# A change to a kernel

A Trainium2 kernel in raw Bass for eight cores. Each change is traced through the code before it is run; then its result is given, and at the end why.

## The inputs

From the reference program:

~~~python
kernel_name = 'mk_adaln_attn_ffn_d1_seqx_r4_4f79ca'
~~~

The reference program's inputs, by name, type and shape, before any split over the cores:

~~~text
x: float32 [8, 512, 256]
cond_256: float32 [8, 64]
L0_cond_Wq: float32 [256, 256]
L0_cond_Wk: float32 [256, 256]
L0_cond_Wv: float32 [256, 256]
L0_cond_Wo: float32 [256, 256]
L0_cond_g1w: float32 [256, 64]
L0_cond_g1b: float32 [256]
L0_cond_b1w: float32 [256, 64]
L0_cond_b1b: float32 [256]
L0_cond_g2w: float32 [256, 64]
L0_cond_g2b: float32 [256]
L0_cond_b2w: float32 [256, 64]
L0_cond_b2b: float32 [256]
L0_cond_gate_w: float32 [1024, 256]
L0_cond_hid_w: float32 [1024, 256]
L0_cond_out_w: float32 [256, 1024]
L0_attn_Wq: float32 [256, 256]
L0_attn_Wk: float32 [256, 256]
L0_attn_Wv: float32 [256, 256]
L0_attn_Wo: float32 [256, 256]
L0_attn_bo: float32 [256]
L0_cond2_q_right: float32 [4, 64]
L0_cond2_spectral_gate: float32 [1, 1, 1, 64]
L0_ffn_w_qr: float32 [4, 256]
L0_ffn_w_kvr: float32 [4, 256]
L0_ffn_w_q: float32 [4, 512, 256]
L0_ffn_w_kv: float32 [4, 1024, 256]
L0_ffn_w_out: float32 [4, 256, 512]
L0_ffn_null_kv: float32 [2, 4, 8, 1, 64]
L0_ffn_null_token: float32 [1, 1, 256]
~~~

## The kernel

This version passes the check below. Parts that the changes do not touch are left out, as marked.

~~~python
from contextlib import ExitStack
import numpy as np
import concourse.bass as bass
from concourse import mybir
F32 = mybir.dt.float32
F32R = mybir.dt.float32r
BF16 = mybir.dt.bfloat16
ALU = mybir.AluOpType
ACT = mybir.ActivationFunctionType
AX = mybir.AxisListType.X
P = 128
NCORES = 8
NB, L, D = 1, 512, 256
NT, ND = L // P, D // P
H, DH = 16, 16
STRIP = 32
HG = H * STRIP // P
HID = 4 * D
NM = HID // P
NLOC, NLIN = 4, 12
LH = NLIN // 2
LW = LH * DH
# ... lines 23 to 25 left out
G, NQ, NK = 4, 256, 128
FH, FD = 8, 64
# ... lines 28 to 44 left out
WB, WB_N = columns([("lq", ND * P), ("lk", ND * P), ("lin", ND * 2 * NLIN * DH), ("wv", ND * D),
                    ("wo_loc", D), ("wo_lin", 2 * D)])
# ... lines 47 to 53 stand in the diff
CR, CR_N = columns([("iota", NQ), ("part", 2), ("after", L), ("from_end", P), ("tile_ends", NT)])
END_ROWS = 3
def phase_dense(nc, t, dr):
    with ExitStack() as ctx:
        ps, co, x1, lcol = t["ps"], t["co"], t["x1"], t["logits"]
        stack_q, x1T, rot = t["stack_q"], t["x1T"], t["rot"]
        NG = H // 4
        NPAIR = H // 2
        def kept(name, shape, dt=F32):
            return ctx.enter_context(nc.sbuf_tensor(name, shape, dt))
        def bank(k, n=1):
            return ps[:, k * BANK:(k + n) * BANK]
        def halves(ap):
            return ap.rearrange("p (a n) -> p a n", a=2)
        def const(name):
            return co[:, CO[name][0]:CO[name][1]]
        ident = const("ident")
# ... lines 71 to 78 left out
        with ExitStack() as gate_hid:
            mlp_hi, mlp_lo = ([gate_hid.enter_context(nc.sbuf_tensor(f"{name}_{part}", [P, ND * HID], F32R))
# ... lines 81 to 83 left out
        for name, parts_ in (("down_hi", mlp_hi), ("down_lo", mlp_lo)):
# ... lines 85 to 91 left out
        wc = kept("wc", [P, ND, 2 * G])
        causal_b = kept("causal_b", [P, P], BF16)
        all_b = kept("all_b", [P, P], BF16)
        ident_b = kept("ident_b", [P, P], BF16)
        kmask = kept("kmask", [LW, 2 * NU, LH])
        with ExitStack() as first:
            def early(name, shape, dt=F32):
                return first.enter_context(nc.sbuf_tensor(name, shape, dt))
            heads_t = early("heads_t", [P, NG // 2, L])
            wa = early("wa", [P, WA_N])
            stack_k = early("stack_k", [P, NPAIR, L], F32R)
            va = early("va", [P, NT, H, STRIP])
# ... lines 104 to 110 stand in the diff
                qk_hi, qk_lo = (parts.enter_context(nc.sbuf_tensor(name, [P, 4, L], F32R))
                                for name in ("qk_hi", "qk_lo"))
                sel = parts.enter_context(nc.sbuf_tensor("sel", [P, 4, 4, P], F32R))
            p_t = early("p_t", [P, 2, 4, L])
        def late(name, shape, dt=F32):
            return ctx.enter_context(nc.sbuf_tensor(name, shape, dt))
# ... lines 117 to 145 left out
        (gate_hi, gate_lo), (hid_hi, hid_lo), (down_hi, down_lo) = mlp(0, ND), mlp(1, ND), mlp(2, NM)
        blq, blk, blin, bwv = (tuple(w(part, WB, n, ND) for part in (wb_hi, wb_lo)) for n in ("lq", "lk", "lin", "wv"))
# ... lines 148 to 150 left out
        sel_raw = const("sel").rearrange("p (s n) -> p s n", s=4)
# ... lines 152 to 155 left out
        ms, msn, inv, ms_b, msn_b, inv_b, half = (part(NT) for _ in range(7))
        gb = part(4 * ND)
        rec_tok = part(8 * NT)
        lneg, lden, lrec = (part(2 * NV) for _ in range(3))
        qmx, qsum, qrec = (part(NT * NLIN) for _ in range(3))
        ks, krec = part(2 * NU)[0:LW, :], part(2 * NU)[0:LW, :]
# ... lines 162 to 173 stand in the diff
            "qn_ready", "ctx_ps", "ctx_read", "ctx_ready", "ql_ps", "ql_ready", "lin_out_ps", "linT_ready",
# ... lines 175 to 179 left out
        def need(eng, name, value):
# ... lines 181 to 191 stand in the diff
            return 2 * (v // 4) + v % 2
        def local_half(h, half):
# ... lines 194 to 201 stand in the diff
            sp.dma_start(x1[:, :, :], dr["x"][0].rearrange("(t p) d -> p t d", p=P)).then_inc(s["x_loaded"], 16)
            sp.dma_start(co[:, 0:CO_NORM], dr["co"][:, 0:CO_NORM]).then_inc(s["consts"], 16)
            sp.dma_start(cw[:, 0:2 * ND, :], dr["cw"][:, 0:2 * ND, :]).then_inc(s["consts"], 16)
# ... lines 205 to 231 left out
        def _(pool):
# ... lines 233 to 236 left out
            def inverse(norm, mean_eps, out):
                pool.wait_ge(s["norm_steps"], 2 * norm + 1)
                pool.tensor_tensor(out, mean_eps, half, ALU.pow).then_inc(s["norm_steps"], 1)
# ... lines 240 to 250 left out
            pool.wait_ge(s["mlp_lo"], 3)
            pool.wait_ge(s["wb_loaded"], 48)
            pool.tensor_copy(wb_hi, wb_raw[:, :]).then_inc(s["wb_parts"], 1)
# ... lines 254 to 259 stand in the diff
            for n in range(2 * ND):
                k, p = n // 2, slice(64 * (n % 2), 64 * (n % 2) + 64)
# ... lines 262 to 264 left out
                pool.tensor_tensor(rot[p, k, :].rearrange("p (o c) -> p o c", o=4), columns_,
                                   coef[p, 2, :, n:n + 1].to_broadcast([64, 4, 64]), ALU.mult).then_inc(s["rot_ready"], 1)
                pool.wait_ge(s["rot_ready"], 2 * n + 1)
# ... lines 268 to 274 stand in the diff
                pool.tensor_tensor(x1[:, k, :], x1[:, k, :], bo[:, :], ALU.add).then_inc(s["bias_added"], 1)
# ... lines 276 to 297 left out
        def _(act):
# ... lines 299 to 314 left out
            def values_a(c):
# ... lines 316 to 318 left out
                for odd in range(2):
                    act.activation(va[:, 2 * c:2 * c + 2, :, :].rearrange("p t (g o j) d -> p (t g) o j d", g=2, o=2)
                                   [:, :, odd, :, DH * odd:DH * odd + DH],
                                   bank(7).rearrange("p (t o j d) -> p t o j d", t=4, o=2, j=4)[:, :, odd, :, :],
                                   ACT.Copy).then_inc(s["va_ready"], 1)
            def maxima_row(g):
# ... lines 325 to 342 stand in the diff
                act.activation(tg[:, m % 2, :], bank(2 + m % 2), ACT.Tanh, scale=0.5).then_inc(s["tg_ready"], 1)
# ... lines 344 to 363 left out
            squares_of(0, x1, hn_a, ms)
            scaled(0, x1, hn_a, inv)
            act.wait_ge(s["hn"], 2)
# ... lines 367 to 373 stand in the diff
            stacked(0)
# ... lines 375 to 380 left out
                stacked(pair)
# ... lines 382 to 396 stand in the diff
            for d in range(ND):
# ... lines 398 to 420 left out
            act.activation(lqT[:, :], bank(2), ACT.Copy, scale=DH ** -0.5).then_inc(s["lqk_ready"], 1)
            def linear_keys(u):
                act.wait_ge(s["lin_ps"], u + 1)
                k_ps = bank(4 + u)[:, NLIN * DH:2 * NLIN * DH]
# ... lines 425 to 430 stand in the diff
                linear_keys(u)
# ... lines 432 to 451 left out
        def _(pe):
# ... lines 453 to 463 left out
            def keep_warm(n, b, idle=stack_k[:, 0, :]):
                for _ in range(n):
                    pe.matmul(bank(b), idle[:, 0:P], idle, start=True, stop=True)
# ... lines 467 to 472 left out
            def select(pair):
# ... lines 474 to 478 left out
                for part, src in enumerate((qk_hi, qk_lo)):
                    for o in range(2):
                        at = (strip + 2 * o) % 4
                        rows = slice(64 * (at // 2), 64 * (at // 2) + 64)
# ... lines 483 to 485 left out
            def values_a(k):
                if k == 0:
                    pe.wait_ge(s["w_rest"], 48)
                if k == 2:
                    pe.wait_ge(s["va_ready"], 2)
                for d in range(ND):
                    last = pe.matmul(bank(7)[:, (k % 2) * D:(k % 2 + 1) * D], hT_a[:, d, k * P:(k + 1) * P], wv[:, d, :],
# ... lines 493 to 503 stand in the diff
                pe.wait_ge(s["smax"], 4 * NT * (g + 1))
                if g == 0:
                    pe.wait_ge(s["va_ready"], 4)
                else:
                    pe.wait_ge(s["mrow_ready"], g)
# ... lines 509 to 567 stand in the diff
                    if pair and k % 2:
                        last.then_inc(s["ao_ps"], 1)
            def routing_weights():
                pe.wait_ge(s["rot_ready"], 4 * ND)
# ... lines 572 to 581 stand in the diff
            def low_products(out, weights, cols):
# ... lines 583 to 602 stand in the diff
                low_products(*gate).then_inc(s["gate_ps"], 1)
                need(pe, "sg_done", m - 1)
                for k in range(ND):
                    high_products(*hidden, k)
                low_products(*hidden).then_inc(s["hid_ps"], 1)
            def null_values():
# ... lines 609 to 612 left out
                for e in range(NE):
                    for g in range(G):
                        last = pe.matmul(bank(0)[STRIP * g:STRIP * (g + 1), 0:D],
# ... lines 616 to 624 stand in the diff
                pe.wait_ge(s["g_lo"], m + 1)
                for d in range(ND):
                    cols = slice(d * P, (d + 1) * P)
                    terms = ((gT_hi, down_hi), (gT_hi, down_lo), (gT_lo, down_hi))
                    for n, (x, wt) in enumerate(terms):
                        last = pe.matmul(bank(6 + d), wt[:, m, cols], x[:, m % 2, :], start=False,
                                         stop=(m == NM - 1 and n == 2), skip_group_check=True)
                    if d == ND - 1 or m == NM - 1:
                        last.then_inc(s["down_ps"], 1)
# ... lines 634 to 734 left out
            work = [((select, 1),), ((values_a, 0),), ((values_a, 1),), ((select, 2),), ((values_a, 2),),
                    ((values_a, 3), (select, 3)), ((select, 4),), ((select, 5),), ((maxima, 0),), ((select, 6),),
# ... lines 737 to 783 stand in the diff
            pe.wait_ge(s["wb_parts"], 2)
            def summed(out, products):
                for n, (x, wt) in enumerate(products):
                    last = pe.matmul(out, x, wt, start=(n == 0), stop=(n == len(products) - 1))
                return last
# ... lines 789 to 799 left out
            def by_token(tile, weights):
                hi, lo = weights
                cols = slice(tile * P, (tile + 1) * P)
# ... lines 803 to 809 stand in the diff
                for h in range(2):
                    last = summed(bank(c)[:, h * D:(h + 1) * D], by_token(2 * c + h, bwv))
# ... lines 812 to 832 left out
# ... lines 833 to 838 stand in the diff
                                     skip_group_check=True)
            last.then_inc(s["lg_ps"], 1)
        @block.vector
        def _(dve):
            n_link = [0]
            def link(ins):
                n_link[0] += 1
                ins.then_inc(s["link"], 1)
                dve.wait_ge(s["link"], n_link[0])
# ... lines 848 to 856 left out
            def maxima(u):
                pair, c, e = unit(u)
                column = 4 * (pair // 2) + 2 * e + pair % 2
                dve.wait_ge(s["s_ps"], u + 1)
                dve.tensor_reduce(mtok[:, c, column:column + 1], bank(score_bank(u)), AX, ALU.max).then_inc(s["smax"], 1)
            def last_maxima_row():
                dve.wait_ge(s["m_ps"], NG)
                dve.wait_ge(s["mrow_back"], 32 * (NG - 1))
# ... lines 865 to 901 stand in the diff
                link(dve.tensor_reduce(nrm[:, 0:1], squares[:, 0:NCORES], AX, ALU.add))
# ... lines 903 to 908 stand in the diff
                link(dve.tensor_tensor(rrot, rrot, const("sign"), ALU.mult))
# ... lines 910 to 914 left out
                for m, (table, src) in enumerate(((left, lrot), (right, rrot))):
                    for a in range(4):
                        for b in range(4):
# ... lines 918 to 923 stand in the diff
                                           coef[:, 1, k:k + 1, :].to_broadcast([P, 4, 4]), ALU.mult))
                    if k:
                        add = dve.tensor_tensor(coef[:, 2, :, :], coef[:, 2, :, :], coef[:, 3, :, :], ALU.add)
                        if k < 3:
# ... lines 928 to 944 stand in the diff
                dve.scalar_tensor_tensor(gT[:, m % 2, :], tg[:, m % 2, :], 1.0, bank(2 + m % 2),
                                         ALU.add, ALU.mult).then_inc(s["tg2_ready"], 1)
# ... lines 947 to 1004 left out
            def gains(cols):
                link(dve.tensor_tensor(cw_cond[:, cols, :], cw[:, cols, :],
                                       const("cond")[:, None, :].to_broadcast([P, 2 * ND, COND]), ALU.mult))
                link(dve.tensor_reduce(gb[:, cols], cw_cond[:, cols, :], AX, ALU.add))
                link(dve.tensor_tensor(gb[:, cols], gb[:, cols], const("cb")[:, cols], ALU.add))
            dve.wait_ge(s["consts"], 32)
# ... lines 1011 to 1016 stand in the diff
                if u == 2:
                    low_part(3)
                maxima(u)
# ... lines 1020 to 1051 stand in the diff
            scale_shift("b", 0, 4, hT, 0)
# ... lines 1053 to 1058 left out
            for m in range(NM):
# ... lines 1060 to 1065 stand in the diff
                dve.tensor_tensor(hTb_lo[:, d, :], bank(6 + d), hTb_hi[:, d, :].bitcast(F32), ALU.subtract)\
                    .then_inc(s["hTb_low"], 1)
# ... lines 1068 to 1112 left out
def phase_routed(nc, t, dr):
    with ExitStack() as ctx:
        def sb(name, shape, dt=F32):
            return ctx.enter_context(nc.sbuf_tensor(name, shape, dt))
        ps, co, x1, logits = t["ps"], t["co"], t["x1"], t["logits"]
# ... lines 1118 to 1164 left out
        def const(name):
            if name in CR:
                return cr[:, CR[name][0]:CR[name][1]]
            return co[:, CO[name][0]:CO[name][1]]
        def bank(k, n=1):
            return ps[:, k * BANK:(k + n) * BANK]
        def halves(ap):
            return ap.rearrange("p (a n) -> p a n", a=2)
        ident = const("ident")
# ... lines 1174 to 1192 left out
        def need(eng, name, value):
            if value > 0:
                eng.wait_ge(s[name], value)
# ... lines 1196 to 1298 left out
            def exps(n, u):
                act.wait_ge(s["fneg_ready"], n * 4 + u + 1)
                if u == 0:
                    need(act, "pT_ps", n * 4)
                    need(act, "pn_ps", n)
                for a in range(4):
                    h, c = 4 * (u % 2) + a, 4 * u + a
                    act.activation(p[:, u // 2, h, :],
                                   bank(2 * (u % 2) + a // 2)[:, (a % 2) * S1:(a % 2 + 1) * S1],
                                   ACT.Exp, bias=fneg[:, c:c + 1],
                                   accum_out=fden[:, c:c + 1]).then_inc(s["exp_done"], 1)
# ... lines 1310 to 1381 left out
            def keep_warm(n, b):
                for _ in range(n):
                    pe.matmul(bank(b), w_hi[:, 0, 0:P], w_hi[:, 0, 0:BANK], start=True, stop=True)
# ... lines 1385 to 1501 left out
            def weigh(n):
                for c in range(2):
                    pe.wait_ge(s["pT_ready"], n * 4 + 3 + c)
                    if c == 0:
                        if n < G - 1:
                            pe.wait_ge(s["score_ready"], n + 2)
                        pe.wait_ge(s["v_ready"], n + 1)
                    else:
                        pe.wait_ge(s["v_ready"], n + 1 if n == G - 1 else n + 2)
                    for b in range(2):
                        for hh in range(2):
                            h = 2 * (2 * c + b) + hh
                            last = pe.matmul(bank(5 - c)[64 * hh:64 * hh + 64, b * NQ:(b + 1) * NQ],
                                             v[:, n % 2, h * FD:(h + 1) * FD], pT[:, h, :], start=True, stop=True)
                    last.then_inc(s["o_ps"], 1)
# ... lines 1517 to 1641 left out
            def link(ins):
                n_link[0] += 1
                ins.then_inc(s["link"], 1)
                dve.wait_ge(s["link"], n_link[0])
# ... lines 1646 to 1662 left out
                    dve.tensor_scalar(hot_t[:, c, :], bank(0), const("part")[:, c:c + 1], None,
                                      ALU.is_equal).then_inc(s["hot_t"], 1)
# ... lines 1665 to 1687 left out
            def maxima(n, u):
                dve.wait_ge(s["s_ps"], n * 4 + u + 1)
                need(dve, "exp_done", n * 16 - 4 * (3 - u))
                dve.tensor_reduce(fneg[:, 4 * u:4 * u + 4].rearrange("p (a c) -> p a c", a=2),
                                  bank(2 * (u % 2), 2).rearrange("p (a n) -> p a n", a=2)[:, :, 0:2 * S1]
                                  .rearrange("p a (c n) -> p a c n", c=2), AX, ALU.max, negate=True)\
                    .then_inc(s["fneg_ready"], 1)
            def reciprocals(n, c):
                dve.wait_ge(s["exp_done"], n * 16 + 8 * c + 8)
                need(dve, "p_ready", n * 2 - 1 + c)
                dve.reciprocal(frec[:, FH * c:FH * c + FH], fden[:, FH * c:FH * c + FH])\
                    .then_inc(s["frec_link"], 1)
# ... lines 1700 to 1830 left out
        t["ps"] = ctx.enter_context(nc.psum_tensor("ps", [P, 8 * BANK], F32))
# ... lines 1832 to 1837 left out
            t["stack_q"] = first.enter_context(nc.sbuf_tensor("stack_q", [P, H // 2, L], F32R))
# ... lines 1839 to 1851 left out
def pack(cols, n, parts, lead=()):
# ... lines 1853 to 1857 left out
def kernel(**inputs):
# ... lines 1859 to 1876 left out
    spread = np.zeros((G, FH, FD, FH), np.float32)
# ... lines 1878 to 1881 left out
    wc = np.stack([pack(WC, WC_N, dict(
        wo=by_tile(r["w_out"][g].T), nk=by_tile(nk[g].reshape(E, 1)),
        nv=by_tile(np.tile(spread[g].reshape(E, FH), (1, 4))))) for g in range(G)])
    row, part = np.arange(P), np.arange(P)
    tri = row[None, :] > part[:, None]
    sel = np.zeros((P, 4, P), np.float32)
    minus = np.zeros((P, 1), np.float32)
    for e in range(2):
        minus[64 * e + MROW] = -1
        for d in range(DH):
            for kind, places in enumerate(((0, 1), (2,), (0, 2), (1,))):
                for at in places:
                    sel[DH * e + d::32, kind, 64 * e + PART_ROWS[at] + d] = 1
    cq = f["cond_256"]
# ... lines 1896 to 1902 stand in the diff
            sg=np.tile(f["L0_cond2_spectral_gate"].reshape(64, 1), (2, 1)),
            sign=np.tile(np.array([1, -1, -1, -1]), (P, 1)),
            nulls=-1.0 * (part[:, None] // FH % 4 == np.array([2, 1])),
            wr=by_tile(np.concatenate([r["w_qr"], r["w_kvr"]]).T),
            cb=np.concatenate([c[n].reshape(ND, P).T for n in ("g1b", "b1b", "g2b", "b2b")], axis=1),
            cond=np.tile(cq[core], (P, 1)), sel=sel.reshape(P, 4 * P), minus=minus,
                  strips=part[:, None] // STRIP == np.arange(4)))
# ... lines 1910 to 1925 left out
~~~

## The check

Each version is built for the chip and then run in the instruction-level simulator with its race detector on. The run must end, and the outputs must be finite and agree with the reference within bounds. A version can fail by a data race, a semaphore race, a deadlock, NaN or inf, wrong values, a read of memory that it has not written, or a refusal by the build. The simulator fills memory that was never written with NaN and refuses most reads of bytes that still belong to an earlier tile.

## Change 1, to the kernel above

~~~diff
--- before.py
+++ after.py
@@ -47,7 +47,7 @@
 WS, WS_N = columns([("wq", ND * E), ("wk", ND * E), ("wv", ND * E)])
 WC, WC_N = columns([("wo", NE * D), ("nk", NE), ("nv", NE * 4 * FH)])
 CO, CO_N = columns([("ident", P), ("cb", 4 * ND), ("cond", COND), ("strips", 4), ("minus", 1), ("sel", 4 * P),
-                    ("causal", P), ("all", P), ("odd", 2),
+                    ("causal", P), ("all", P),
                     ("cmask", 64), ("bmask", LH), ("qleft", NCORES), ("qright", 4), ("sg", 1),
                     ("sign", 4), ("nulls", 2), ("wr", ND * 2 * G)])
 CO_NORM, CO_FIRST = CO["cond"][1], CO["sel"][1]
@@ -104,7 +104,7 @@
             osb = early("osb", [P, 2, L])
             hn_a = early("hn_a", [P, NT, D])
             hT_a = early("hT_a", [P, ND, L])
-            rec_rows = hn_a[:, 0:2, :].rearrange("p t (k n) -> p (t k) n", n=P)
+            shares_tok = hn_a[:, :, :].rearrange("p (o t) (k n) -> p o (t k) n", o=2, n=P)
             mtok = early("mtok", [P, NT, H])
             mrow = early("mrow", [4, L], F32R)
             with ExitStack() as parts:
@@ -162,12 +162,12 @@
         nrm, lrot, rrot, squares = part(4), part(4), part(4), part(NCORES + 4)
         coef = tab[:, 0:64].rearrange("p (m a b) -> p m a b", m=4, a=4)
         s = {n: ctx.enter_context(nc.semaphore(n)) for n in (
-            "x_loaded", "consts", "w_first", "w_rest", "raw_loaded", "wb_loaded", "setup_pool", "sel_loaded", "spread_ps",
+            "x_loaded", "consts", "w_first", "w_rest", "raw_loaded", "wb_loaded", "setup_pool", "sel_loaded",
             "link", "squares", "norm_steps", "hn", "hn_act", "hTa_ps", "hTa_ready", "qk_ps", "hi_ready", "lo_ready",
             "sel_ps", "stack_ready", "v_ps", "va_ready", "s_ps", "smax", "m_ps", "mrow_ready", "mrow_back",
-            "st_ps", "exp_done", "pv_done", "osb_ready", "mixed", "den_ps", "den_read", "rspread_ready",
+            "st_ps", "exp_done", "pv_done", "osb_ready", "last_osb", "den_ps", "shares_done", "turned_back",
             "oT_ready", "ao_ps", "xm_ready", "mlp_hi", "mlp_lo", "rot_steps", "norms_inv", "rot_ready",
-            "wc_ps", "tables",
+            "tables",
             "wb_parts", "hTb_ps", "hTb_ready", "hTb_high", "hTb_low", "gate_ps", "hid_ps",
             "tg_ready", "tg2_ready", "sg_done", "g_hi", "g_lo", "down_ps", "yT_ready", "lqk_ps", "lqk_ready",
             "lin_ps", "k_parts", "lin_read", "lv_ps", "lv_ready", "ke_ready", "qe_ready", "qrec_ready", "kk_ready",
@@ -181,11 +181,10 @@
             if value > 0:
                 eng.wait_ge(s[name], value)
         UNITS, LEAD = NT * H, 24
-        DEN_BANKS = (7, 7, 1, 7)
+        ROUTING = 2 * NLIN * DH
         WARM = 14
+        LEAD_FILL, FILL = 12, 6
         STEPS = NT * NG
-        def units_in(step):
-            return range(min(LEAD + 4 * step, UNITS), min(LEAD + 4 * step + 4, UNITS))
         def unit(u):
             return u // (2 * NT), u % (2 * NT) // 2, u % 2 if u < LEAD else 1 - u % 2
         def local_head(v):
@@ -194,8 +193,15 @@
             return 4 * (h // 2) + 2 * half + h % 2
         def score_bank(u):
             return u % 3 if u < LEAD else u % 2
-        def exp_banks(step, b):
-            return 2 if b else 4
+        def exp_banks(h):
+            return 2 if h % 2 else 4
+        def weigh_bank(g, half):
+            return 1 if half and g == NG - 1 else 6
+        def half_cols(half):
+            return slice(half * 2 * P, (half + 1) * 2 * P)
+        def den_bank(g, half):
+            return 4 if g == NG - 1 and half else 7
+        BACK_BANKS, SUM_BANKS = ((0, 0), (5, 3)), (0, 2)
         block = ctx.enter_context(nc.Block())
         @block.sync
         def _(sp):
@@ -254,6 +260,7 @@
             pool.wait_ge(s["wb_parts"], 1)
             pool.tensor_tensor(wb_lo[:, :], wb_raw[:, :], wb_hi.bitcast(F32), ALU.subtract)\
                 .then_inc(s["wb_parts"], 1)
+            inverse(1, msn_b, inv_b)
             pool.wait_ge(s["rot_steps"], 2)
             pool.tensor_tensor(nrm[:, 2:4], nrm[:, 0:2], half[:, 0:2], ALU.pow).then_inc(s["norms_inv"], 1)
             pool.wait_ge(s["rot_steps"], 3)
@@ -268,7 +275,6 @@
                 pool.tensor_tensor(rot_t[p, k, :, :], columns_,
                                    coef[p, 2, n, :, None].to_broadcast([64, 4, 64]), ALU.mult).then_inc(s["rot_ready"], 1)
             pool.wait_ge(s["rot_ready"], 4 * ND)
-            inverse(1, msn_b, inv_b)
             pool.wait_ge(s["hTb_low"], ND)
             pool.memset(vb[:, :, :, :], 1.0).then_inc(s["setup_pool"], 1)
             for k in range(NT):
@@ -325,18 +331,25 @@
                 act.wait_ge(s["m_ps"], g + 1)
                 need(act, "mrow_back", 32 * g)
                 act.activation(mrow[:, :], bank(7)[0:4, :], ACT.Copy).then_inc(s["mrow_ready"], 1)
-            def exps(step, b):
-                act.wait_ge(s["st_ps"], 4 * step + 2 * b + 2)
+            def exps(h):
+                step, b = h // 2, h % 2
+                act.wait_ge(s["st_ps"], 2 * h + 2)
                 if step >= 2 and b == 0:
                     act.wait_ge(s["pv_done"], step - 1)
-                act.activation(p_t[:, step % 2, 2 * b:2 * b + 2, :], halves(bank(exp_banks(step, b), 2)), ACT.Exp, scale=0.25)\
+                act.activation(p_t[:, step % 2, 2 * b:2 * b + 2, :], halves(bank(exp_banks(h), 2)), ACT.Exp, scale=0.25)\
                     .then_inc(s["exp_done"], 1)
             def heads_out(g):
                 act.wait_ge(s["pv_done"], NT * (g + 1))
-                if g >= 2:
-                    act.wait_ge(s["den_ps"], 2)
-                    act.wait_ge(s["mixed"], 1)
                 act.activation(osb[:, g % 2, :], bank(6), ACT.Copy).then_inc(s["osb_ready"], 1)
+            def last_heads_out():
+                act.wait_ge(s["pv_done"], STEPS)
+                act.wait_ge(s["den_ps"], 2)
+                act.activation(osb[:, 1, half_cols(0)], bank(weigh_bank(NG - 1, 0))[:, half_cols(0)], ACT.Copy)\
+                    .then_inc(s["osb_ready"], 1)
+            def shares_back(half):
+                act.wait_ge(s["turned_back"], half + 2)
+                act.activation(heads_t[:, 1, half_cols(half)], bank(BACK_BANKS[1][half])[:, half_cols(half)], ACT.Copy)\
+                    .then_inc(s["oT_ready"], 1)
             def gate_tanh(m):
                 act.wait_ge(s["gate_ps"], m + 1)
                 need(act, "tg2_ready", m - 1)
@@ -367,7 +380,7 @@
             act.wait_ge(s["hTa_ps"], ND)
             act.activation(hT_a[:, 1, :], bank(5), ACT.Identity, scale=gb[:, 1:2], bias=gb[:, 3:4]).then_inc(s["hTa_ready"], 1)
             act.wait_ge(s["sel_loaded"], 16)
-            for strip in range(4):
+            for strip in (0, 2):
                 act.activation(sel[:, strip, :, :], sel_raw, ACT.Copy, scale=const("strips")[:, strip:strip + 1])
             for o in range(3):
                 high_part(o)
@@ -382,15 +395,15 @@
             maxima_row(0)
             for pair in range(6, NPAIR):
                 stacked(pair)
-            for step in range(STEPS):
-                g, kt = step // NT, step % NT
-                exps(step, 0)
-                if kt == 2 and g + 1 < NG - 1:
-                    maxima_row(g + 1)
-                exps(step, 1)
-                if kt == 0 and 0 < g < NG - 1:
-                    heads_out(g - 1)
-            heads_out(NG - 1)
+            for h in range(2 * STEPS):
+                exps(h)
+                if h in (3, 11):
+                    maxima_row(h // 8 + 1)
+                if h in (9, 17):
+                    heads_out(h // 8 - 1)
+            last_heads_out()
+            shares_back(0)
+            shares_back(1)
             act.wait_ge(s["xm_ready"], 1)
             squares_of(1, xm, hn_b, ms_b)
             scaled(1, xm, hn_b, inv_b)
@@ -425,6 +438,8 @@
                 act.activation(k_pos[:, u, :], k_ps, ACT.Relu)
                 act.activation(k_e[:, u, :], k_ps, ACT.Relu, scale=-1.0).then_inc(s["k_parts"], 1)
                 if u == NT - 1:
+                    act.activation(wc[:, :, :], bank(7)[:, ROUTING:ROUTING + 4 * G].rearrange("p (k n) -> p k n", k=ND), ACT.Copy)\
+                        .then_inc(s["tables"], 1)
                     act.wait_ge(s["k_parts"], NT)
                     act.activation(k_e[:, :, :], k_e[:, :, :], ACT.Exp, scale=-1.0).then_inc(s["ke_ready"], 1)
             for u in range(NT):
@@ -493,11 +508,13 @@
                                      start=(d == 0), stop=(d == ND - 1))
                 if k % 2:
                     last.then_inc(s["v_ps"], 1)
-            def scores(u):
+            def scores(u, filled=False):
                 pair, c, e = unit(u)
                 rows = slice(64 * e, 64 * e + 64)
                 pe.wait_ge(s["stack_ready"], 2 * (pair + 1))
                 need(pe, "smax", u - 2 if u < LEAD + 2 else u - 1)
+                if filled:
+                    keep_warm(1, score_bank(u))
                 pe.matmul(bank(score_bank(u)), stack_q[rows, pair, c * P:(c + 1) * P], stack_k[rows, pair, :],
                           start=True, stop=True).then_inc(s["s_ps"], 1)
             def maxima(g):
@@ -509,59 +526,60 @@
                 for k in range(NT):
                     last = pe.transpose(bank(7 if g < NG - 1 else 0)[0:4, k * P:(k + 1) * P], mtok[:, k, 4 * g:4 * g + 4], ident)
                 last.then_inc(s["m_ps"], 1)
-            def scores_less_max(step, j):
+            def scores_less_max(h):
+                step, b = h // 2, h % 2
                 g, kt = step // NT, step % NT
-                if kt == 0 and j == 0:
+                if kt == 0 and b == 0:
                     pe.wait_ge(s["mrow_back"], 32 * (g + 1))
-                h, b = 4 * g + j, j // 2
-                if j % 2 == 0:
-                    need(pe, "exp_done", 2 * step + b - 1)
-                if step == 0 and j == 0:
-                    pe.wait_ge(s["stack_ready"], 2 * NPAIR)
-                    pe.wait_ge(s["va_ready"], 4)
-                if step == 0 and b:
+                need(pe, "exp_done", h - 1)
+                if h == 1:
                     pe.wait_ge(s["smax"], LEAD)
-                rows = slice(64 * (h % 2), 64 * (h % 2) + 64)
-                pe.matmul(bank(exp_banks(step, b) + j % 2), stack_k[rows, h // 2, kt * P:(kt + 1) * P],
-                          stack_q[rows, h // 2, :], start=True, stop=True).then_inc(s["st_ps"], 1)
-            def weigh(step):
+                pair = 2 * g + b
+                for e in range(2):
+                    rows = slice(64 * e, 64 * e + 64)
+                    pe.matmul(bank(exp_banks(h) + e), stack_k[rows, pair, kt * P:(kt + 1) * P],
+                              stack_q[rows, pair, :], start=True, stop=True).then_inc(s["st_ps"], 1)
+            def weigh(step, half):
                 g, kt = step // NT, step % NT
                 pe.wait_ge(s["exp_done"], 2 * step + 2)
-                if step == 0:
-                    pe.wait_ge(s["va_ready"], 4)
-                if kt == 0 and g:
+                if kt == 0 and g and half == 0:
                     pe.wait_ge(s["osb_ready"], g)
+                if step == STEPS - NT and half:
+                    pe.wait_ge(s["smax"], UNITS)
+                cols = half_cols(half)
                 for j in range(4):
-                    last = pe.matmul(bank(6)[STRIP * j:STRIP * (j + 1), :],
-                                     va[:, kt, 4 * g + j, :], p_t[:, step % 2, j, :],
-                                     start=(kt == 0), stop=(kt == NT - 1))
-                last.then_inc(s["pv_done"], 1)
-            def turned_heads(g):
-                pe.wait_ge(s["osb_ready"], g + 1)
-                if g == 0:
-                    pe.wait_ge(s["mrow_ready"], NG - 1)
-                if g == 2:
-                    pe.wait_ge(s["smax"], UNITS)
+                    last = pe.matmul(bank(weigh_bank(g, half))[STRIP * j:STRIP * (j + 1), cols],
+                                     va[:, kt, 4 * g + j, :], p_t[:, step % 2, j, cols],
+                                     start=(kt == 0 and (half == 0 or g == NG - 1)), stop=(kt == NT - 1),
+                                     skip_group_check=True)
+                if half or step == STEPS - 1:
+                    last.then_inc(s["pv_done"], 1)
+            def turned_heads(g, tiles=range(NT)):
+                half = tiles[0] // 2
+                if half:
+                    pe.wait_ge(s["last_osb"], 1)
                 else:
-                    need(pe, "den_read", g)
-                if g == 3:
-                    pe.wait_ge(s["oT_ready"], 1)
-                for k in range(NT):
-                    last = pe.transpose(bank(DEN_BANKS[g])[:, k * P:(k + 1) * P], osb[:, g % 2, k * P:(k + 1) * P], ident)
+                    pe.wait_ge(s["osb_ready"], g + 1)
+                    if g == 0:
+                        pe.wait_ge(s["mrow_ready"], NG - 1)
+                    need(pe, "shares_done", g)
+                for k in tiles:
+                    last = pe.transpose(bank(den_bank(g, half))[:, k * P:(k + 1) * P], osb[:, g % 2, k * P:(k + 1) * P], ident)
                 last.then_inc(s["den_ps"], 1)
-            def spread(pair):
-                pe.wait_ge(s["rspread_ready"], pair + 1)
-                for k in range(NT):
-                    last = pe.transpose(bank(7)[:, k * P:(k + 1) * P], rec_rows[:, k, :], ident)
-                last.then_inc(s["spread_ps"], 1)
+            def shares_back(pair, tiles=range(NT)):
+                half = tiles[0] // 2
+                if pair == 0:
+                    pe.wait_ge(s["mrow_ready"], NG)
+                pe.wait_ge(s["shares_done"], 2 + 2 * pair + half)
+                for k in tiles:
+                    last = pe.transpose(bank(BACK_BANKS[pair][half])[:, k * P:(k + 1) * P], shares_tok[:, pair, k, :], ident)
+                last.then_inc(s["turned_back"], 1)
             def output_a(pair, tiles):
-                pe.wait_ge(s["oT_ready"], pair + 1)
+                pe.wait_ge(s["oT_ready"], 1 + pair * (1 + tiles[0] // 2))
                 if pair == 0:
                     pe.wait_ge(s["w_rest"], 48)
-                    pe.wait_ge(s["mrow_ready"], NG)
-                    pe.wait_ge(s["den_read"], 3)
                 for k in tiles:
-                    last = pe.matmul(bank(k // 2)[:, (k % 2) * D:(k % 2 + 1) * D],
+                    last = pe.matmul(bank(SUM_BANKS[k // 2])[:, (k % 2) * D:(k % 2 + 1) * D],
                                      heads_t[:, pair, k * P:(k + 1) * P], wo[:, pair, :],
                                      start=(pair == 0 and k % 2 == 0), stop=(pair == 1 and k % 2 == 1),
                                      skip_group_check=True)
@@ -572,10 +590,10 @@
                 wr = const("wr").rearrange("p (k n) -> p k n", k=ND)
                 for d in range(ND):
                     for k in range(ND):
-                        last = pe.matmul(bank(2)[:, d * 2 * G:(d + 1) * 2 * G],
+                        last = pe.matmul(bank(7)[:, ROUTING + d * 2 * G:ROUTING + (d + 1) * 2 * G],
                                          rot_t[:, k, :, :].rearrange("p i c -> p (i c)")[:, d * P:(d + 1) * P],
-                                         wr[:, k, :], start=(k == 0), stop=(k == ND - 1))
-                last.then_inc(s["wc_ps"], 1)
+                                         wr[:, k, :], start=False, stop=(k == ND - 1), skip_group_check=True)
+                return last
             def high_products(out, weights, cols, k):
                 for wt in weights:
                     pe.matmul(out, wt[:, k, cols], hTb_hi[:, k, :], start=(k == 0 and wt is weights[0]), stop=False)
@@ -583,20 +601,23 @@
                 for k in range(ND):
                     last = pe.matmul(out, weights[0][:, k, cols], hTb_lo[:, k, :], start=False, stop=(k == ND - 1))
                 return last
-            def gate_hidden(m):
+            def gate_parts(m):
                 cols = slice(m * P, (m + 1) * P)
-                gate, hidden = (bank(2 + m % 2), (gate_hi, gate_lo), cols), (bank(4 + m % 2), (hid_hi, hid_lo), cols)
-                if m == 0:
-                    pe.wait_ge(s["mlp_lo"], 3)
-                    pe.wait_ge(s["tables"], 1)
-                    for k in range(ND):
-                        pe.wait_ge(s["hTb_high"], k + 1)
-                        high_products(*gate, k)
-                        high_products(*hidden, k)
-                    pe.wait_ge(s["hTb_low"], ND)
+                return (bank(2 + m % 2), (gate_hi, gate_lo), cols), (bank(4 + m % 2), (hid_hi, hid_lo), cols)
+            def first_gate_hidden():
+                pe.wait_ge(s["mlp_lo"], 3)
+                for k in range(ND):
+                    pe.wait_ge(s["hTb_high"], k + 1)
+                    for m in range(2):
+                        for part in gate_parts(m):
+                            high_products(*part, k)
+                pe.wait_ge(s["hTb_low"], ND)
+                for m in range(2):
+                    gate, hidden = gate_parts(m)
                     low_products(*gate).then_inc(s["gate_ps"], 1)
                     low_products(*hidden).then_inc(s["hid_ps"], 1)
-                    return
+            def gate_hidden(m):
+                gate, hidden = gate_parts(m)
                 need(pe, "tg2_ready", m - 1)
                 for k in range(ND):
                     high_products(*gate, k)
@@ -616,9 +637,9 @@
                                          weights(g, "nv")[:, e, :],
                                          weights(g, "wo")[:, e, :], start=(e == 0), stop=(e == NE - 1))
                 last.then_inc(s["nvw_ps"], 1)
-            def residual():
+            def residual(tiles):
                 for d in range(ND):
-                    for k in range(NT):
+                    for k in tiles:
                         pe.matmul(bank(6 + d)[:, k * P:(k + 1) * P], xm[:, k, d * P:(d + 1) * P], ident,
                                   start=(k == 0), stop=False, skip_group_check=True)
             def down(m):
@@ -737,47 +758,54 @@
                     ((select, 7),), ()]
             for n, stages in enumerate(work):
                 for u in range(2 * n, 2 * n + 2):
-                    scores(u)
+                    scores(u, LEAD_FILL <= u)
                 for stage, which in stages:
                     stage(which)
-            for step in range(STEPS):
-                g, kt = step // NT, step % NT
-                units = units_in(step)
-                for j in range(4):
-                    scores_less_max(step, j)
-                    if units:
-                        scores(units[j])
-                    if kt == 2 and j == 1 and g + 1 < NG:
-                        maxima(g + 1)
-                    if step in (11, 12) and j == 1:
-                        keep_warm(1, 1)
-                if step:
-                    weigh(step - 1)
-                if step in (9, 11, 13):
-                    turned_heads((step - 9) // 2)
-                if step == 12:
-                    spread(0)
-                if step >= 14:
-                    output_a(0, range(2 * step - 28, 2 * step - 26))
-            weigh(STEPS - 1)
+            pe.wait_ge(s["stack_ready"], 2 * NPAIR)
+            pe.wait_ge(s["va_ready"], 4)
+            keep_warm(FILL, 4)
+            for h in range(2):
+                scores_less_max(h)
+                scores(LEAD + 2 * h)
+                scores(LEAD + 2 * h + 1)
+            for h in range(2 * STEPS):
+                if h + 2 < 2 * STEPS:
+                    scores_less_max(h + 2)
+                for u in (LEAD + 2 * h + 4, LEAD + 2 * h + 5):
+                    if u < UNITS:
+                        scores(u)
+                if h in (2, 10, 18):
+                    maxima(h // 8 + 1)
+                if h % 2:
+                    weigh(h // 2, 0)
+                elif h:
+                    weigh(h // 2 - 1, 1)
+                if h in (19, 21, 26):
+                    turned_heads(h // 2 - 9 if h < 26 else 2)
+                if h == 23:
+                    shares_back(0)
+                if h in (28, 30):
+                    output_a(0, [h // 2 - 14])
+            weigh(STEPS - 1, 1)
+            output_a(0, [2])
+            turned_heads(NG - 1, range(0, 2))
+            output_a(0, [3])
+            turned_heads(NG - 1, range(2, NT))
+            shares_back(1, range(0, 2))
+            shares_back(1, range(2, NT))
+            output_a(1, range(0, 2))
+            output_a(1, range(2, NT))
+            for c in range(2):
+                pe.wait_ge(s["xm_ready"], c + 1)
+                residual(range(2 * c, 2 * c + 2))
             pe.wait_ge(s["mlp_hi"], 3)
-            keep_warm(3, 5)
-            turned_heads(NG - 1)
-            keep_warm(4, 5)
-            spread(1)
-            keep_warm(3, 5)
-            output_a(1, range(NT))
-            routing_weights()
-            pe.wait_ge(s["xm_ready"], 2)
-            residual()
             idle = down_hi[:, 0:2, :].rearrange("p k n -> p (k n)")
-            keep_warm(5, 5, idle)
+            keep_warm(2, 5, idle)
             transposes(hn_b, 0, "hTb_ps", "hn", 2, "hn_act")
-            keep_warm(4, 5, idle)
-            for m in range(NM):
+            first_gate_hidden()
+            for m in range(2, NM):
                 gate_hidden(m)
-                if m > 1:
-                    down(m - 2)
+                down(m - 2)
             down(NM - 2)
             down(NM - 1)
             null_values()
@@ -803,7 +831,10 @@
                 return [pair for k in range(ND) for pair in ((hTb_hi[:, k, cols], hi[:, k, :]), (hTb_hi[:, k, cols], lo[:, k, :]),
                                                              (hTb_lo[:, k, cols], hi[:, k, :]))]
             def linear_parts(u):
-                summed(bank(4 + u)[:, 0:2 * NLIN * DH], by_token(u, blin)).then_inc(s["lin_ps"], 1)
+                last = summed(bank(4 + u)[:, 0:2 * NLIN * DH], by_token(u, blin))
+                if u == NT - 1:
+                    last = routing_weights()
+                last.then_inc(s["lin_ps"], 1)
             def values_b(c):
                 if c == 0:
                     pe.wait_ge(s["nvw_steps"], G)
@@ -833,6 +864,7 @@
             keep_warm(5, 3, idle)
             for d in range(ND):
                 pe.wait_ge(s["x1T_ready"], d + 1)
+                pe.wait_ge(s["tables"], 1)
                 for k in range(NT):
                     last = pe.matmul(bank(2)[:, 2 * G * k:2 * G * (k + 1)], x1T[:, d, k * P:(k + 1) * P],
                                      wc[:, d, :], start=(d == 0 and k == 0), stop=(d == ND - 1 and k == NT - 1),
@@ -865,37 +897,32 @@
                 dve.tensor_copy(mrow[:, :], bank(0)[0:4, :]).then_inc(s["mrow_ready"], 1)
             def heads_out(g):
                 dve.wait_ge(s["pv_done"], NT * (g + 1))
-                dve.wait_ge(s["mixed"], g // 2)
+                dve.wait_ge(s["den_ps"], g - 1)
                 dve.tensor_copy(osb[:, g % 2, :], bank(6)).then_inc(s["osb_ready"], 1)
-            def even_heads(pair):
-                dve.wait_ge(s["osb_ready"], 2 * pair + 1)
-                link(dve.tensor_scalar(heads_t[:, pair, :], osb[:, 0, :], const("odd")[:, 0:1], None, ALU.mult))
-            def odd_heads(pair):
-                dve.wait_ge(s["osb_ready"], 2 * pair + 2)
-                dve.scalar_tensor_tensor(heads_t[:, pair, :], osb[:, 1, :], const("odd")[:, 1:2],
-                                         heads_t[:, pair, :], ALU.mult, ALU.add).then_inc(s["mixed"], 1)
-            def reciprocals(g):
-                dve.wait_ge(s["den_ps"], g + 1)
-                if g == 2:
-                    dve.wait_ge(s["rspread_ready"], 1)
-                dve.reciprocal(rec_tok.rearrange("p (k j o) -> p k j o", k=NT, o=2)[:, :, :, g % 2],
-                               bank(DEN_BANKS[g]).rearrange("p (k j o d) -> p k j o d", k=NT, o=2, d=DH)[:, :, :, 1 - g % 2, 0])\
-                    .then_inc(s["den_read"], 1)
-            def reciprocal_rows(pair):
-                dve.wait_ge(s["den_read"], 2 * pair + 2)
-                dve.tensor_copy(rec_rows.rearrange("p t (h d) -> p (t h) d", d=DH),
-                                rec_tok[:, :, None].to_broadcast([P, 8 * NT, DH])).then_inc(s["rspread_ready"], 1)
-            def normalized(pair):
-                dve.wait_ge(s["mixed"], pair + 1)
-                dve.wait_ge(s["spread_ps"], pair + 1)
-                dve.tensor_tensor(heads_t[:, pair, :], heads_t[:, pair, :], bank(7), ALU.mult)\
-                    .then_inc(s["oT_ready"], 1)
+            def last_heads_out():
+                dve.wait_ge(s["pv_done"], STEPS + 1)
+                dve.wait_ge(s["den_ps"], 2)
+                dve.tensor_copy(osb[:, 1, half_cols(1)], bank(weigh_bank(NG - 1, 1))[:, half_cols(1)]).then_inc(s["last_osb"], 1)
+            def shares(g, half=0, parts_=1):
+                o, tiles = g % 2, range(2 * half, NT if parts_ == 1 else 2 * half + 2)
+                n = 4 * len(tiles)
+                dve.wait_ge(s["den_ps"], g + half + 1)
+                need(dve, "shares_done", g - 1 + half)
+                src = bank(den_bank(g, half))[:, tiles[0] * P:(tiles[-1] + 1) * P].rearrange("p (j o d) -> p j o d", o=2, d=DH)
+                rec = rec_tok[:, 16 * o + 4 * tiles[0]:16 * o + 4 * tiles[0] + n]
+                link(dve.reciprocal(rec, src[:, :, 1 - o, 0]))
+                dve.tensor_tensor(shares_tok[:, g // 2, tiles[0]:tiles[-1] + 1, :].rearrange("p k (j o d) -> p (k j) o d", o=2, d=DH)
+                                  [:, :, o, :], src[:, :, o, :], rec[:, :, None].to_broadcast([P, n, DH]), ALU.mult)\
+                    .then_inc(s["shares_done"], 1)
+            def shares_back():
+                dve.wait_ge(s["turned_back"], 1)
+                dve.tensor_copy(heads_t[:, 0, :], bank(BACK_BANKS[0][0])).then_inc(s["oT_ready"], 1)
             def scaled(norm, src, out, inverse):
                 dve.wait_ge(s["norm_steps"], 2 * norm + 2)
                 for k in range(NT // 2):
                     dve.tensor_scalar(out[:, k, :], src[:, k, :], inverse[:, k:k + 1], None, ALU.mult)\
                         .then_inc(s["hn"], 1)
-            def rotations():
+            def rotation_norms():
                 ql, qr = const("qleft"), const("qright")
                 link(dve.tensor_tensor(squares[:, 0:NCORES], ql, ql, ALU.mult))
                 link(dve.tensor_tensor(squares[:, NCORES:NCORES + 4], qr, qr, ALU.mult))
@@ -903,6 +930,8 @@
                 link(dve.tensor_reduce(nrm[:, 1:2], squares[:, NCORES:NCORES + 4], AX, ALU.add))
                 dve.tensor_scalar(nrm[:, 0:1], nrm[:, 0:1], 1e-8, None, ALU.add).then_inc(s["rot_steps"], 1)
                 dve.tensor_scalar(nrm[:, 1:2], nrm[:, 1:2], 1e-8, None, ALU.add).then_inc(s["rot_steps"], 1)
+            def rotation_tables():
+                ql, qr = const("qleft"), const("qright")
                 dve.wait_ge(s["norms_inv"], 1)
                 link(dve.tensor_scalar(lrot, ql[:, 0:4], nrm[:, 2:3], None, ALU.mult))
                 link(dve.tensor_scalar(rrot, qr, nrm[:, 3:4], const("sg"), ALU.mult, ALU.mult))
@@ -918,6 +947,7 @@
                             q, sgn = table[a][b]
                             last = dve.tensor_scalar(coef[:, m, a, b:b + 1], src[:, q:q + 1], float(sgn), None, ALU.mult)
                 link(last)
+            def rotation_products():
                 for k in range(4):
                     o = coef[:, 2 if k == 0 else 3, :, :]
                     link(dve.tensor_tensor(o, coef[:, 0, :, k:k + 1].to_broadcast([P, 4, 4]),
@@ -928,17 +958,18 @@
                             link(add)
                         else:
                             add.then_inc(s["rot_steps"], 1)
-            def constants():
+            def attention_constants():
                 dve.tensor_copy(kmask[:, :, :], co[0:LW, None, CO["bmask"][0]:CO["bmask"][1]]
                                 .to_broadcast([LW, 2 * NU, LH]))
+                dve.tensor_copy(causal_b[:, :], const("causal"))
+                dve.tensor_copy(all_b[:, :], const("all"))
+                dve.tensor_copy(ident_b[:, :], ident)
+            def routing_constants():
                 dve.wait_ge(t["routing_loaded"], 32)
                 for out, name in ((t["mask_b"], "after"), (t["from_end"], "from_end"), (t["tile_ends"], "tile_ends")):
                     rows = out.shape[0]
                     dve.tensor_copy(out[:, :], t["cr"][0:rows, CR[name][0]:CR[name][1]])
                 dve.memset(t["ones_b"][:, :], 1.0)
-                dve.tensor_copy(causal_b[:, :], const("causal"))
-                dve.tensor_copy(all_b[:, :], const("all"))
-                dve.tensor_copy(ident_b[:, :], ident)
             def swiglu(m):
                 dve.wait_ge(s["tg_ready"], m + 1)
                 need(dve, "g_lo", m - 1)
@@ -1011,6 +1042,9 @@
             gains(slice(0, 2 * ND))
             scaled(0, x1, hn_a, inv)
             scale_shift("a", 4, 0, hT_a, 0)
+            dve.wait_ge(s["sel_loaded"], 16)
+            for strip in (1, 3):
+                dve.tensor_scalar(sel[:, strip, :, :], sel_raw, const("strips")[:, strip:strip + 1], None, ALU.mult)
             for o in range(3):
                 low_part(o)
             for u in range(LEAD):
@@ -1020,32 +1054,23 @@
             for u in range(LEAD, UNITS):
                 maxima(u)
             last_maxima_row()
-            reciprocals(0)
+            shares(0)
             dve.wait_ge(s["w_rest"], 48)
-            even_heads(0)
-            odd_heads(0)
             gains(slice(2 * ND, 4 * ND))
-            reciprocals(1)
-            reciprocal_rows(0)
+            shares(1)
+            shares_back()
             heads_out(2)
-            even_heads(1)
-            normalized(0)
-            reciprocals(2)
-            rotations()
-            constants()
-            odd_heads(1)
-            reciprocals(3)
-            reciprocal_rows(1)
-            normalized(1)
+            shares(2)
+            attention_constants()
+            last_heads_out()
+            shares(3, 0, 2)
+            shares(3, 1, 2)
             for c in range(2):
                 dve.wait_ge(s["ao_ps"], c + 1)
                 dve.tensor_tensor(xm[:, 2 * c:2 * c + 2, :], x1[:, 2 * c:2 * c + 2, :],
-                                  halves(bank(c)), ALU.add).then_inc(s["xm_ready"], 1)
+                                  halves(bank(SUM_BANKS[c])), ALU.add).then_inc(s["xm_ready"], 1)
             squares_of(1, xm, hn_b, ms_b, msn_b)
             scaled(1, xm, hn_b, inv_b)
-            dve.wait_ge(s["wc_ps"], 1)
-            dve.tensor_copy(wc[:, :, :], bank(2)[:, 0:4 * G].rearrange("p (k n) -> p k n", k=ND))\
-                .then_inc(s["tables"], 1)
             dve.wait_ge(s["hTb_ps"], 2)
             scale_shift("b", 0, 4, hT, 1)
             dve.wait_ge(s["hTb_high"], 1)
@@ -1060,6 +1085,14 @@
                 swiglu(m)
                 if m:
                     gated_low(m - 1)
+                if m == 1:
+                    rotation_norms()
+                if m == 2:
+                    rotation_tables()
+                if m == 3:
+                    rotation_products()
+                if m == 4:
+                    routing_constants()
             gated_low(NM - 1)
             for d in range(ND):
                 dve.wait_ge(s["yT_ready"], d + 1)
@@ -1896,7 +1929,6 @@
     def consts(core):
         return pack(CO, CO_N, dict(
             ident=np.eye(P), causal=np.where(tri, -CBIG, 0.0), all=np.full((P, P), -CBIG),
-            odd=(part[:, None] // DH % 2 == np.arange(2)),
             cmask=(part[:, None] % 64 == np.arange(64)), bmask=(part[:, None] // DH == np.arange(LH)),
             qleft=np.tile(cq.T, (2, 1)),
             qright=np.tile(f["L0_cond2_q_right"].T, (2, 1)),
~~~

### Trace

1. Hunks, in order.
 - `odd` leaves CO and its pack. `rec_rows` becomes `shares_tok`, a view of all of `hn_a`.
 - Semaphores: `spread_ps`, `mixed`, `den_read`, `rspread_ready`, `wc_ps` go; `last_osb`, `shares_done`, `turned_back` come.
 - New helpers: `exp_banks(h)`, `weigh_bank`, `den_bank`, `BACK_BANKS`, `SUM_BANKS`.
 - Pool: `inverse(1)` moves before the `rot_steps` waits.
 - ACT: half-step exps, `last_heads_out`, `shares_back`, two `sel` strips, and the `wc` copy from bank 7.
 - PE: a half-step attention loop, split weigh, output banks 0 and 2, residual in two parts, `first_gate_hidden`, routing weights inside `linear_parts(3)`.
 - DVE: `shares`, two `sel` strips, rotation work inside the swiglu loop, constants split in two.

2. Do the constants still line up? `odd` leaves both the column list and `pack`; its readers `even_heads` and `odd_heads` are gone. No printed line uses it.

3. `sel`: ACT writes strips 0 and 2, DVE writes 1 and 3 after `sel_loaded` 16. Could PE read strip 1 early? DVE's writes precede `low_part(0)`, so a `lo_ready` wait covers them in DVE's FIFO. The waits inside `select` are left out; it multiplies `qk_lo` as well as `qk_hi` for each pair, so it needs `lo_ready` for pair 0, which uses strips 0 and 2 if its left-out strip index is 0. Strips 1 and 3 are then covered.

4. Score banks. For u<24 the banks are u%3, with `smax` u-2. u=24 (bank 0) needs unit 21 read: smax 22, equal to u-2. u=25 (bank 1) needs unit 22: 23, correct. u=26 needs unit 24: 25, equal to u-1. The filler matmul for u≥12 comes after that wait and writes the same bank, which `start=True` then replaces. It reads `stack_k` pair 0, covered by `stack_ready`. `keep_warm(FILL, 4)` follows `stack_ready` 16, when the select banks have been read.

5. Exp banks. `scores_less_max(h)` waits `exp_done` h-1, so exps(h-2), on the same two banks, is over. h=1 takes bank 2 after `smax` 24, and unit 23 was its last score. The main loop issues units 28,29 at h=0 and 62,63 at h=17. The `maxima` waits are 32, 48 and 64 at h=2, 10, 18; units issued are 34, 50 and 64, enough each time.

6. Cycle between PE and ACT? exps(4) waits `pv_done` 1, from weigh(0,1) at h=2, which needs only exps(0..2). ACT's row 1 after exps(3) needs `m_ps` 2, also from h=2. slm(8), at h=6, needs `mrow_back` 64, which follows row 1. weigh(4,0) at h=9 needs `osb_ready` 1: ACT copies after exps(9), whose scores PE issued at h=7, with `pv_done` 4 from h=8. h=17 repeats it. slm(24) at h=22 needs `mrow_back` 128, which DVE's last row feeds from `m_ps` 4 at h=18. No cycle.

7. Written bits in bank 6. For g<3 only half 0 of kt 0 has `start=True`. A first_mm clears the whole bank over the quadrants it writes, so half 1 at kt 0 finds clear bits and overwrites; kt 1 to 3 accumulate. weigh(4,0) would clear half 1 of group 0, but weigh(3,1) is finished and `osb_ready` is awaited. For g=3, half 1 moves to bank 1 with its own start, after `smax` 64.

8. `pv_done`: steps 0 to 14 give 15 by half 1, weigh(15,0) gives 16, weigh(15,1) gives 17. ACT waits 16 and reads bank 6; DVE waits 17 and reads bank 1. Both wait `den_ps` 2 before `osb` slot 1. Whether a left-out line reads count 16 as the end of all weighing cannot be seen.

9. Shares. turned_heads(0), (1), (2) run at h=19, 21, 26 in bank 7, each behind `shares_done` 0, 1, 2. DVE's `heads_out(2)` must come before weigh(12,0) at h=25: its predecessors need `den_ps` 2 (h=21) and `turned_back` 1 (h=23), so it does. Group 3 uses bank 7 tiles 0,1 (`shares_done` 3) and bank 4 tiles 2,3 (`last_osb` 1, exps finished by `exp_done` 32). DVE waits `den_ps` 4 and 5.

10. Shapes: src is [P,16,2,16], or [P,8,2,16] for a half. `rec` covers 16o+4·tile up to 32, equal to `part(8 * NT)`. The reciprocal is joined by `link`. The product takes one PSUM input and one SBUF input, legal for VectorE. Even groups fill o=0, odd groups o=1, matching `va`'s value lanes and the former mask.

11. Turning back: pair 0 into bank 0 after `mrow_ready` 4; pair 1 into banks 5 and 3 with `shares_done` 4 and 5. ACT waits `turned_back` 2 and 3; `oT_ready` reaches 2 and 3, exactly what `output_a(1, ...)` awaits. Sums: bank 0 starts at h=28 after DVE's copy; bank 2 starts after `exp_done` 32. Tiles 1 and 3 find clear bits. `ao_ps` rises at tiles 1 and 3.

12. Does `xm` tile 0 overwrite something alive? PE finished every `shares_tok` read before `ao_ps` 1; only `heads_t` and `wo` remain in use. The old code also left those in use when `ao_ps` reached 1. ACT's last `heads_t` write is what PE's `oT_ready` 3 wait catches. Buffer positions are left out.

13. Residual in two parts: start at k=0 only, per bank 6 and 7; tiles 2 and 3 then find clear bits. Bank 6 was read (`osb_ready` 4), bank 7 too (`shares_done` 4). `first_gate_hidden` opens groups in banks 2 to 5, one group per bank. Bank 2 is free by `xm_ready` 2, bank 3 by `oT_ready` 3, bank 4 by `shares_done` 5, bank 5 by `oT_ready` 2. Gate m=2 needs `tg2_ready` 1.

14. Rotations: Pool now waits `norm_steps` 3 first, which DVE gives before swiglu. `rot_steps` 2 comes at m=1, `norms_inv` is awaited at m=2, `rot_steps` 3 comes at m=3. `rot_ready` reaches 8 as `routing_weights` wants. PE waits for it only after all down products, so DVE is not held.

15. Routing in bank 7: columns 384 to 399, fitting 512. `linear_parts(3)` starts on columns 0:384 and clears the bank's bits, so start=False at k=0 overwrites and k=1 adds. The increment sits on the last routing matmul. ACT copies [P,2,8] after `lin_ps` 4, and PE waits `tables` 1 before `wc`. The copy follows the last `k_parts` increment, so a later writer of bank 7 guarded by `k_parts` alone would race; that writer is left out. `ke_ready` comes after the copy and would cover it.

16. Weighing: no printed line shows a fault. The riskiest new access is the copy of `wc` from bank 7; its producer side is closed by `act.wait_ge(s["lin_ps"], u + 1)` and its consumer side by `pe.wait_ge(s["tables"], 1)`. The remaining risk is an unseen reuse of bank 7 or of aliased buffers, which would be a data race. The forecast is a pass.

Verdict before the run: it passes the check (chance of passing: 77 in 100).

### Result

The version failed with a data race.

~~~text
PsumBankConflict: PSUM bank conflict (core 0): DVE READ(ps) and the earlier Activation READ(ps) both use PSUM bank 7, partitions 0-31, and nothing orders them: the earlier instruction is Activation instruction #110 and engine DVE is only synchronized with Activation instructions through #109.
Prior Instruction I-398 : ACT Activation out=[dt.float32@wc_set:[[16, 128], [1, 16]]] in=[dt.float32@ps_set+3968:[[4096, 128], [1, 16]], 0, 1, 0] func=ActivationFunctionType.Copy  update:S[tables]++1
Current Instruction I-1994 : DVE TensorReduce wait:S[k_parts]>=4 out=[dt.float32@small_set+152:[[512, 128], [1, 12]]] in=[dt.float32@ps_set+3584:[[4096, 128], [16, 12], [1, 16]]] op=AluOpType.max axis=AxisListType.X  update:S[link]++1
~~~

## Trying a fix

Step 15 named this hazard, though as a later writer. The unseen access is DVE's I-1994, a read of bank 7 waiting only `k_parts` 4, which reaches Activation #109. The `wc` copy is #110 (I-398), so it must run before that last increment.

~~~diff
--- before.py
+++ after.py
@@ -436,9 +436,10 @@
                 act.wait_ge(s["lin_ps"], u + 1)
                 k_ps = bank(4 + u)[:, NLIN * DH:2 * NLIN * DH]
+                if u == NT - 1:
+                    act.activation(wc[:, :, :], bank(7)[:, ROUTING:ROUTING + 4 * G].rearrange("p (k n) -> p k n", k=ND), ACT.Copy)\
+                        .then_inc(s["tables"], 1)
                 act.activation(k_pos[:, u, :], k_ps, ACT.Relu)
                 act.activation(k_e[:, u, :], k_ps, ACT.Relu, scale=-1.0).then_inc(s["k_parts"], 1)
                 if u == NT - 1:
-                    act.activation(wc[:, :, :], bank(7)[:, ROUTING:ROUTING + 4 * G].rearrange("p (k n) -> p k n", k=ND), ACT.Copy)\
-                        .then_inc(s["tables"], 1)
                     act.wait_ge(s["k_parts"], NT)
                     act.activation(k_e[:, :, :], k_e[:, :, :], ACT.Exp, scale=-1.0).then_inc(s["ke_ready"], 1)
~~~

The copy still follows `lin_ps` 4 and now precedes the fourth `k_parts` increment on the same in-order engine, so DVE's existing wait covers all three Activation reads of bank 7. No count changes, and nothing the copy needs comes from a later ACT instruction, so no cycle arises. What remains is a second fault after this point in the left-out part, or wrong values that the race stopped from being compared. Chance of passing: 86 in 100.

The patched version passed the check.

The run confirms that the reordered copy closes the reported conflict and that no second fault follows in the check; the patched version was not run on a chip. The patch cures the fault and keeps the change whole. It gives up the chance for the two Relus of `linear_keys(NT - 1)`, and DVE's reduce behind `k_parts` 4, to go before the copy. A DVE wait on `tables` ahead of that reduce, in left-out lines, would be another place to mend.

## Why change 1 failed

The rule is on the Trainium skill's PSUM page: two engines may not access one bank × quadrant at the same time, read against read and disjoint columns included. Before the change, DVE itself copied `wc` out of bank 2, and the last ACT access to bank 7 in `linear_keys(NT - 1)` was the `k_e` Relu that carries the increment.

On a chip such a pair raises `PSUM_COLLISION`, with mostly wrong data for the colliding readers when they overlap; this kernel's overlap there is not run.

The trace in hindsight. Step 15 met the right place and passed it. It looked only for "a later writer" and leaned on `ke_ready`; the PSUM rule makes a second reader on another engine just as bad. Bank 7 also holds `linear_parts(3)`'s columns 0:384. ACT takes only `NLIN * DH:2 * NLIN * DH` for keys, so columns 0:192 are left for another access. Its line is left out, and the message shows it to be DVE's, behind `k_parts` 4. The new copy placed after that increment was therefore the doubtful line.

Step 16 closed the copy's producer by `lin_ps` and its consumer by `tables`, but neither wait orders the copy against DVE's read of the bank. Its "remaining risk" was again put as unseen reuse, though the DVE access reads columns 0:192, the result that `linear_parts(3)` itself put in the bank. The patched version leaves both waits as they were and moves only the copy.

To carry over. When a change adds a PSUM access on one engine, check that a wait orders it, one way or the other, against every access that another engine makes to the same bank and quadrant, reads and disjoint columns included.
